# A change to a kernel

A Trainium2 kernel in raw Bass. Each change is traced through the code before it is run; then its result is given, and at the end why.

## The inputs

The reference program's inputs, by name, type and shape:

~~~text
L0_attn_x: float32 [8, 512, 256]
L0_attn_Wq: float32 [256, 256]
L0_attn_bq: float32 [256]
L0_attn_Wk: float32 [256, 256]
L0_attn_bk: float32 [256]
L0_attn_Wv: float32 [256, 256]
L0_attn_bv: float32 [256]
L0_ffn_gate_w: float32 [8, 256]
L0_ffn_gate_b: float32 [8]
L0_ffn_rms_w: float32 [8]
L0_ffn_w1: float32 [8, 256, 512]
L0_ffn_b1: float32 [8, 512]
L0_ffn_w2: float32 [8, 512, 256]
L0_ffn_b2: float32 [8, 256]
L1_attn_Wq: float32 [256, 16, 64]
L1_attn_Wkv_down: float32 [256, 64]
L1_attn_Wk_up: float32 [64, 16, 64]
L1_attn_Wv_up: float32 [64, 16, 64]
L1_attn_Wout: float32 [16, 64, 256]
L1_ffn_attention_mask: float32 [4, 1, 1024, 1024]
L1_ffn_position_ids: int32 [4, 1024]
L1_ffn_router_w: float32 [256, 1]
L1_ffn_router_b: float32 [1]
L1_ffn_wq: float32 [256, 256]
L1_ffn_wk: float32 [256, 256]
L1_ffn_wv: float32 [256, 256]
L1_ffn_wo: float32 [256, 256]
L1_ffn_w1: float32 [256, 1024]
L1_ffn_w2: float32 [1024, 256]
L1_ffn_ln1: float32 [256]
L1_ffn_ln2: float32 [256]
~~~

## The kernel

This version passes the check below. Parts that the changes do not touch are left out, as marked.

~~~python
from contextlib import ExitStack
import numpy as np
import concourse.bass as bass
from concourse import mybir
F32 = mybir.dt.float32
F16 = mybir.dt.float16
I32 = mybir.dt.int32
U32 = mybir.dt.uint32
ALU = mybir.AluOpType
ACT = mybir.ActivationFunctionType
AX = mybir.AxisListType
P = 128
BATCH, SEQ, D = 8, 512, 256
TILES = SEQ // P
KD = D // P
EXPERTS, EXPERT_HID = 8, 512
HID_TILES = EXPERTS * EXPERT_HID // P
HEADS, HEAD_DIM = 16, 16
# ... lines 19 to 22 left out
RSQRT_STEPS = 11
# ... lines 24 to 44 left out
def rsqrt_newton(dve, step, at, v, y, t):
    rsqrt_start(dve, step, at, v, y)
    for n in range(3):
        rsqrt_step(dve, step, at + 2 + 3 * n, v, y, t)
# ... lines 49 to 72 left out
def pool_variance(pool, step, at, stats, col, const, var, minus_half):
# ... lines 74 to 78 left out
    pool.tensor_tensor(squares, stats[:, :, 2], stats[:, :, 5], ALU.add).then_inc(step, 1)
# ... lines 80 to 85 left out
    pool.tensor_tensor(squares, squares, eps, ALU.add).then_inc(step, 1)
    pool.wait_ge(step, at + 8)
    pool.tensor_tensor(var, gap, squares, ALU.add).then_inc(step, 1)
    pool.wait_ge(step, at + 9)
    pool.tensor_tensor(minus_half, var, minus, ALU.mult).then_inc(step, 1)
def pool_newton(pool, step, at, const, minus_half, y, t):
    for n in range(3):
# ... lines 93 to 97 left out
        pool.tensor_tensor(t, t, const[:, 5, :], ALU.add).then_inc(step, 1)
# ... lines 99 to 110 left out
LATENT = 64
MLA_HEADS, MLA_DIM = 16, 64
# ... lines 113 to 125 left out
class LatentSources:
    def __init__(self, nc, stack, program, io):
        def sb(name, shape, dt=F32):
            return stack.enter_context(nc.sbuf_tensor(f"latent_{name}", shape, dt, side="right"))
        def sem(name):
            return program.enter_context(nc.semaphore(f"latent_{name}"))
# ... lines 132 to 137 left out
        self.down = sb("down", [P, KD, LATENT])
        self.k_in, self.v_in, self.q_in = sem("k_in"), sem("v_in"), sem("q_in")
        self.out_in, self.down_in = sem("out_in"), sem("down_in")
    def load(self, sp):
# ... lines 142 to 146 left out
        sp.dma_start(self.down[:, :, :], io["Wkv_down"].rearrange("(k p) c -> p k c", p=P)).then_inc(self.down_in, 16)
class RouterEarly:
# ... lines 149 to 151 left out
    def __init__(self, nc, stack):
        def sb(name, shape):
            return stack.enter_context(nc.sbuf_tensor(f"router_{name}", shape, F32))
# ... lines 155 to 174 left out
    def weigh(self, dve, step, at, x, col, scratch, slots):
        if at + col >= slots:
            dve.wait_ge(step, at + col - slots + 1)
# ... lines 178 to 181 left out
def expert_and_head_layers(nc, keep, x, ident, early, sources, io):
    with ExitStack() as ctx:
        def sb(name, shape, dt=F32):
            return ctx.enter_context(nc.sbuf_tensor(name, shape, dt))
        def sem(name):
            return keep.enter_context(nc.semaphore(name))
# ... lines 188 to 209 left out
        for e in range(EXPERTS):
# ... lines 211 to 213 left out
            rows = slice(e * EXPERT_HID // P, (e + 1) * EXPERT_HID // P)
            chunks.append((io["w2"][e].rearrange("(j p) d -> p j d", p=P), (EXPERT_HID // P, D),
                           w2_hi[:, rows, :], w2_lo[:, rows, :]))
        for w, lo, hi in ((io["Wq"], 0, D), (io["Wk"], D, 2 * D), (io["Wv"], 2 * D, QKV)):
# ... lines 218 to 230 left out
        def split_chunk_head(act, c):
# ... lines 232 to 237 left out
            act.activation(chunks[c][2], staged(c), ACT.Copy, scale=WS).then_inc(chunk_head, 1)
# ... lines 239 to 302 left out
        up_done = sem("up_done")
        gelu_done = sem("gelu_done")
        tail_done = sem("g_tail_done")
        down_done = sem("down_done")
# ... lines 307 to 331 left out
        HALF = TILES // 2
# ... lines 333 to 370 left out
        def pe_stage(pe, n, freed):
            odd, first, last_stage = n % 2, n == 0, n == STAGES - 1
            def up(ht):
                if ht == 0:
                    pe.wait_ge(y_split, 4 * (n + 1))
                if first and ht % (EXPERT_HID // P) == 0:
                    pe.wait_ge(chunk_tail, 2 * (ht // (EXPERT_HID // P) + 1))
                if not (first and ht < 4):
                    pe.wait_ge(gelu_done, 2 * (n * HID_TILES + ht - 3))
                cols = slice(ht * P, (ht + 1) * P)
                for k in range(KD):
                    last = split_matmul(pe, hid[:, ht % 4, :], w1_hi[:, k, cols], w1_lo[:, k, cols],
                                        y_hi[:, odd, k, :], y_lo[:, odd, k, :], k == 0, k == KD - 1)
                last.then_inc(up_done, 1)
            def down(ht):
                if ht == 0 and not first:
                    pe.wait_ge(acc_out, 2 * n)
                pe.wait_ge(tail_done, n * HID_TILES + ht + 1)
                for k in range(KD):
                    cols = slice(k * P, (k + 1) * P)
                    last = split_matmul(pe, acc[:, k, :], w2_hi[:, ht, cols], w2_lo[:, ht, cols],
                                        g_hi[:, ht % GBUF, :], g_lo[:, ht % GBUF, :],
                                        ht == 0, ht == HID_TILES - 1)
                last.then_inc(down_done, 1)
            for ht in range(AHEAD):
                up(ht)
            for ht in range(HID_TILES):
# ... lines 398 to 418 left out
                for b in range(BATCH):
                    if slot == z_slot[b] + 4:
                        pe.wait_ge(normed, TILES * (norm_of(0, b) + 1))
                        pe.wait_ge(*freed)
                        transpose_tiles(pe, y, turn, ident[:, :]).then_inc(z_turned, 1)
# ... lines 424 to 435 left out
                if ht == NEXT_AT and not last_stage:
                    pe.wait_ge(normed, TILES * (norm_of(1, n) + 1))
                    pe.wait_ge(*freed)
                    transpose_tiles(pe, y, turn, ident[:, :]).then_inc(y_turned, 1)
# ... lines 440 to 452 left out
        def copy_acc(act, n):
            act.wait_ge(down_done, n * HID_TILES)
# ... lines 455 to 457 left out
        def add_stage(dve, n, batch):
            dve.wait_ge(acc_turned, n)
            dve.wait_ge(gate_step, n * GATE_STEPS)
            for t in range(TILES):
                xt = x[:, batch, t, :]
                dve.scalar_tensor_tensor(xt, turn_rows[:, t, :], half_gain[:, t:t + 1], xt,
                                         ALU.mult, ALU.add).then_inc(x_added, 1)
# ... lines 465 to 468 left out
        def gate_norm(dve, n, part):
# ... lines 470 to 480 left out
            dve.tensor_reduce(ms, logit_sq[:, :, :], AX.X, ALU.add).then_inc(gate_step, 1)
            dve.wait_ge(gate_step, at + 4)
            dve.tensor_scalar(ms, ms, 1.0 / EXPERTS, F32_EPS, ALU.mult, ALU.add).then_inc(gate_step, 1)
# ... lines 484 to 496 left out
        def gate_gain(dve, n):
# ... lines 498 to 500 left out
            dve.tensor_reduce(s, logit[:, :, :], AX.X, ALU.add).then_inc(gate_step, 1)
            dve.wait_ge(gate_step, at + 1)
            dve.tensor_scalar(s, s, 1e-6, 1.0, ALU.mult, ALU.add).then_inc(gate_step, 1)
# ... lines 504 to 507 left out
        def split_turned(dve, hi, lo, turned, count, split, at):
            dve.wait_ge(turned, count)
            for k in range(KD):
                dve.tensor_copy(hi[:, k, :], turn[:, k, :]).then_inc(split, 1)
            dve.wait_ge(split, at + KD)
            for k in range(KD):
                dve.tensor_tensor(lo[:, k, :], turn[:, k, :], hi[:, k, :], ALU.subtract).then_inc(split, 1)
        def rows_qkv(dve, j, t):
            at = HEAD_STEPS * j + tile_at(t)
            dve.wait_ge(qkv_done, TILES * j + t + 1)
            dve.scalar_tensor_tensor(qk[:, :], turn[:, 0, :], 1.0 / WS, qkv_bias[:, 0:2 * D],
                                     ALU.mult, ALU.add).then_inc(head_step, 1)
            dve.scalar_tensor_tensor(v_rows[:, t, :].rearrange("p (d j) -> p d j", d=HEAD_DIM),
                                     turn[:, 1, 0:D].rearrange("p (d j) -> p d j", d=HEAD_DIM), 1.0 / WS,
                                     qkv_bias[:, 2 * D:QKV].rearrange("p (j d) -> p d j", d=HEAD_DIM),
                                     ALU.mult, ALU.add).then_inc(head_step, 1)
# ... lines 524 to 534 left out
            dve.tensor_tensor(out[:, :, :, 1], r[2], r[3], ALU.add).then_inc(head_step, 1)
        def rows_score(dve, j, t, g):
# ... lines 537 to 546 left out
            dve.tensor_reduce(score[:, row:row + GROUP, :], pr, AX.X, ALU.add).then_inc(head_step, 1)
        def half_rows(i):
            return slice(i * HALF * HEADS, (i + 1) * HALF * HEADS)
        def score_shift(dve, j, i):
            at = HEAD_STEPS * j + tile_at(HALF * (i + 1) - 1) + 16
            rows = half_rows(i)
            dve.wait_ge(head_step, at)
            dve.tensor_reduce(s_col[:, 0, rows], score[:, rows, :], AX.X, ALU.max).then_inc(head_step, 1)
# ... lines 555 to 558 left out
        def score_sum(dve, j, i):
            at = HEAD_STEPS * j + value_at(HALF * i) - 2
            rows = half_rows(i)
            dve.wait_ge(head_exp, 2 * j + i + 1)
            dve.tensor_reduce(s_col[:, 1, rows], score[:, rows, :], AX.X, ALU.add).then_inc(head_step, 1)
            dve.wait_ge(head_step, at + 1)
            dve.reciprocal(s_col[:, 2, rows], s_col[:, 1, rows]).then_inc(head_step, 1)
        def rows_values(dve, j, t, g):
# ... lines 567 to 575 left out
            dve.tensor_reduce(o_rows[:, t, g * GROUP * HEAD_DIM:(g + 1) * GROUP * HEAD_DIM].rearrange(
                "p (i d) -> p i d", d=HEAD_DIM), pr, AX.X, ALU.add).then_inc(head_step, 1)
        def add_attention(dve, j):
# ... lines 579 to 584 left out
            dve.tensor_tensor(x[:, j, :, :], x[:, j, :, :], o_rows[:, :, :], ALU.add).then_inc(head_step, 1)
# ... lines 586 to 599 left out
        def pool_stage(pool, n):
            first = n == 0
            for ht in range(HID_TILES):
                g = ht % GBUF
                pool.wait_ge(gelu_done, 2 * (n * HID_TILES + ht + 1))
                if not (first and ht < GBUF):
                    pool.wait_ge(down_done, n * HID_TILES + ht - GBUF + 1)
# ... lines 607 to 679 left out
        def act_stage(act, n):
# ... lines 681 to 683 left out
            for ht in range(HID_TILES):
                slot = n * HID_TILES + ht
                g = ht % GBUF
                act.wait_ge(up_done, n * HID_TILES + ht + 1)
                if not (first and ht < GBUF):
                    act.wait_ge(down_done, n * HID_TILES + ht - GBUF + 1)
# ... lines 690 to 700 left out
                for b in range(BATCH):
                    if due == z_slot[b] + 3:
                        apply_norm(act, norm_of(0, b), b)
                    if due == z_slot[b] + 5:
                        act.wait_ge(z_turned, b + 1)
                        for k in range(KD):
                            act.activation(z_hi[:, k, :], turn[:, k, :], ACT.Copy).then_inc(z_split, 1)
                    for i in range(2):
                        if due == piece_slot[b][SHIFT_PIECE[i]] + 3:
                            act.wait_ge(head_step, HEAD_STEPS * b + tile_at(HALF * (i + 1) - 1) + 18)
# ... lines 711 to 714 left out
                if ht == NEXT_AT + LAG + 1 and not last_stage:
                    act.wait_ge(y_turned, n + 2)
                    for k in range(KD):
                        act.activation(y_hi[:, 1 - odd, k, :], turn[:, k, :], ACT.Copy).then_inc(y_split, 1)
# ... lines 719 to 751 left out
        with nc.Block() as block:
            @block.tensor
            def _(pe):
                small_turns(pe)
                pe.wait_ge(normed, TILES)
                transpose_tiles(pe, y, turn, ident[:, :]).then_inc(y_turned, 1)
# ... lines 758 to 805 left out
ROWS = 64
TAKEN = ROWS - 1
PAIRS = BATCH // 2
ALL_TILES = BATCH * TILES
FFN = 1024
ROUTED_EXT = D + 4
SENTINEL = -3.0e38
MASK_FLOOR = -1.0e38
RMS_EPS = 1e-6
TWO_PI_PARTS = (6.28125, 0.0019350051879882812, 3.019916050561733e-07)
ROUND = 1.5 * 2.0 ** 23
class LatentWeights:
    def __init__(self, nc, stack):
        def sb(name, shape, dt=F32):
            return stack.enter_context(nc.sbuf_tensor(f"mla_{name}", shape, dt))
# ... lines 821 to 831 left out
class LatentFold:
    FIRST_BANK = 3
    def __init__(self, nc, stack, sem, ps, ident, sources, weights):
        def sb(name, shape, dt=F32):
            return stack.enter_context(nc.sbuf_tensor(f"fold_{name}", shape, dt))
        self.ps, self.ident, self.to = ps, ident, weights
        self.wq, self.wk, self.wv, self.wout = sources.wq, sources.wk, sources.wv, sources.wout
        self.down = sources.down
# ... lines 840 to 856 left out
        ps, first = self.ps, self.FIRST_BANK
# ... lines 858 to 877 left out
    def fold(self, pe, m):
# ... lines 879 to 883 left out
        for i in range(2):
            bank = self.bank(m, i)
            rows = slice(i * MLA_DIM, (i + 1) * MLA_DIM)
# ... lines 887 to 892 left out
    def turned_copies(self, act):
        for i, w in enumerate((self.wk_t, self.wv_t)):
            act.wait_ge(self.turned, i + 1)
            act.activation(w[:, :, :].rearrange("p m c -> p (m c)"), self.ps[:, self.FIRST_BANK + i, :],
                           ACT.Copy).then_inc(self.turn_out, 1)
        for n in range(4):
            act.wait_ge(self.turned, n + 3)
            act.activation(self.wq_t[:, 2 * n:2 * n + 2, :].rearrange("p m d -> p (m d)"),
                           self.ps[:, self.FIRST_BANK + (2, 3, 4, 0)[n], :], ACT.Copy).then_inc(self.turn_out, 1)
    def folded_copies(self, act, m):
# ... lines 903 to 905 left out
        for i in range(2):
            rows = slice(i * LATENT, (i + 1) * LATENT)
# ... lines 908 to 910 left out
    def constants(self, pool):
# ... lines 912 to 931 left out
        pool.tensor_scalar(self.down[:, :, :], self.down[:, :, :], WS, None, ALU.mult).then_inc(self.down_step, 1)
        pool.wait_ge(self.down_step, 1)
        for i in range(2):
            pool.tensor_copy(to.down_hi[:, :, i, :], self.down[:, :, :]).then_inc(self.down_step, 1)
# ... lines 936 to 948 left out
def routed_layer(nc, keep, tag, x, ident, early, io, out=None, sources=None, latent=None):
    with ExitStack() as ctx:
        def sb(name, shape, dt=F32):
            return ctx.enter_context(nc.sbuf_tensor(f"{tag}_{name}", shape, dt))
        def sem(name):
            return keep.enter_context(nc.semaphore(f"{tag}_{name}"))
        ps = ctx.enter_context(nc.psum_tensor(f"{tag}_ps", [P, 8, 512], F32))
        y = sb("y", [P, BATCH, TILES, ROUTED_EXT])
        one_hot = sb("one_hot", [P, PAIRS, TILES, 2, ROWS])
        slot_hot = sb("slot_hot", [P, PAIRS, TILES, P], F16)
        stay = sb("stay", [P, TILES, BATCH])
        xs = sb("xs", [P, PAIRS, ROUTED_EXT])
# ... lines 961 to 963 left out
        w1 = sb("w1", [P, KD, FFN])
        w2 = sb("w2", [P, FFN // P, D])
        ln1 = sb("ln1", [P, D])
        ln2 = sb("ln2", [P, D])
# ... lines 968 to 970 left out
        with ExitStack() as part:
            def tmp(name, shape, dt=F32):
                return part.enter_context(nc.sbuf_tensor(f"{tag}_{name}", shape, dt))
            def tsem(name):
                return keep.enter_context(nc.semaphore(f"{tag}_{name}"))
# ... lines 976 to 991 left out
            fold = LatentFold(nc, part, tsem, ps, ident, sources, latent) if latent is not None else None
# ... lines 993 to 999 left out
            with nc.Block() as block:
                @block.sync
                def _(sp):
# ... lines 1003 to 1005 left out
                    sp.dma_start(w1[:, :, :], io["w1"].rearrange("(k p) n -> p k n", p=P)).then_inc(weights_in, 16)
                    sp.dma_start(w2[:, :, :], io["w2"].rearrange("(f p) n -> p f n", p=P)).then_inc(weights_in, 16)
                    sp.dma_start(ln1[:, :], io["ln1"].partition_broadcast(P)).then_inc(weights_in, 16)
                    sp.dma_start(ln2[:, :], io["ln2"].partition_broadcast(P)).then_inc(weights_in, 16)
# ... lines 1010 to 1026 left out
                def _(dve):
# ... lines 1028 to 1036 left out
                    dve.tensor_scalar(flat_w, flat_w, early.bias[:, 0:1], None, ALU.add).then_inc(weigh_step, 1)
# ... lines 1038 to 1072 left out
                    dve.tensor_tensor_scan(cum, ones_row, taken, 0.0, ALU.mult, ALU.add).then_inc(pick_step, 1)
# ... lines 1074 to 1076 left out
                    dve.tensor_scalar(slot, slot, -1.0, None, ALU.add).then_inc(pick_step, 1)
# ... lines 1078 to 1082 left out
                def _(pe):
                    pe.transpose(ps[:, 1, 0:16], early.pos_rows_f[:, :], ident[0:16, 0:16]).then_inc(cols_turned, 1)
# ... lines 1085 to 1087 left out
                    for t in range(TILES):
                        last = pe.transpose(ps[0:BATCH, 0, t * P:(t + 1) * P], w_col[:, :, t], ident[:, :])
                    last.then_inc(rows_turned, 1)
                    if fold is not None:
                        for m in range(FOLDS_EARLY):
                            fold.fold(pe, m)
                    pe.wait_ge(pick_step, 2 + 2 * (ROWS // 8) + 9)
                    for i, r in ((0, 5), (1, 3)):
                        for t in range(TILES):
                            at = 64 * i + t * BATCH
                            last = pe.transpose(ps[:, 2, at:at + BATCH], row[:, r, t * P:(t + 1) * P],
                                                ident[0:BATCH, 0:BATCH])
                    last.then_inc(cols_turned, 1)
                    if fold is not None:
# ... lines 1102 to 1104 left out
                def _(act):
                    if fold is not None:
                        fold.turned_copies(act)
                    for b in range(BATCH):
                        if b == early.BATCHES:
                            act.wait_ge(norm_step, COLUMNS_AT)
                        if fold is not None and b >= BATCH - FOLDS_EARLY:
                            fold.folded_copies(act, b - BATCH + FOLDS_EARLY)
                        for t in range(TILES):
                            col = TILES * b + t
                            act.activation(y[:, b, t, 0:D], x[:, b, t, :], ACT.Identity, bias=shift[:, col:col + 1],
                                           scale=rstd[:, col:col + 1])
                    if fold is not None:
# ... lines 1118 to 1124 left out
        h_t = sb("h_t", [P, KD, PAIRS * P])
        col = sb("col", [P, 4, PAIRS])
# ... lines 1127 to 1133 left out
        s = sb("s", [P, 2, HEADS, ROWS])
# ... lines 1135 to 1138 left out
        x1 = sb("x1", [P, PAIRS, D])
        gel = qk_t[:, :, :, :].rearrange("p r a n -> p (r a n)").rearrange("p (f n) -> p f n", f=FFN // P)
        proc = s[:, 0, :, :].rearrange("p h c -> p (h c)").rearrange("p (r d) -> p r d", r=PAIRS)
        proc_hi = sb("proc_hi", [P, PAIRS, D], F16)
        proc_lo = sb("proc_lo", [P, PAIRS, D], F16)
# ... lines 1144 to 1153 left out
        rms_step = sem("rms_step")
        h_turned = sem("h_turned")
        h_out = sem("h_out")
# ... lines 1157 to 1166 left out
        s_step = sem("s_step")
# ... lines 1168 to 1174 left out
        ot_out = sem("ot_out")
        wo_done = sem("wo_done")
        x1_out = sem("x1_out")
        up_done = sem("up_done")
        gel_out = sem("gel_out")
        down_done = sem("down_done")
        proc_step = sem("proc_step")
        put_done = sem("put_done")
# ... lines 1183 to 1201 stand in the diff
            n = PAIRS * HEAD_DIM // 2
            a, k, r = ang[:, 0, :], ang[:, 1, :], ang[:, 2:4, :]
            dve.tensor_tensor(a.rearrange("p (r i) -> p r i", r=PAIRS),
                              xs[:, :, D + 1:D + 2].to_broadcast([P, PAIRS, HEAD_DIM // 2]),
                              inv_freq[:, :].unsqueeze(1).to_broadcast([P, PAIRS, HEAD_DIM // 2]),
                              ALU.mult).then_inc(ang_step, 1)
            at = 1
            for i, quarter in enumerate((0.0, 0.25)):
                dve.wait_ge(ang_step, at)
                dve.tensor_scalar(k, a, float(1.0 / (2.0 * np.pi)), quarter, ALU.mult, ALU.add).then_inc(ang_step, 1)
                dve.wait_ge(ang_step, at + 1)
                dve.tensor_scalar(k, k, ROUND, None, ALU.add).then_inc(ang_step, 1)
                dve.wait_ge(ang_step, at + 2)
                dve.tensor_scalar(k, k, ROUND, None, ALU.subtract).then_inc(ang_step, 1)
                src = a
                for m, part in enumerate(TWO_PI_PARTS):
                    dve.wait_ge(ang_step, at + 3 + m)
                    dve.scalar_tensor_tensor(r[:, i, :], k, -part, src, ALU.mult, ALU.add).then_inc(ang_step, 1)
                    src = r[:, i, :]
                dve.wait_ge(ang_step, at + 6)
                dve.tensor_scalar(r[:, i, :], r[:, i, :], float(np.pi / 2) * i, float(np.float32(np.pi)) * (1 - 1e-7),
                                  ALU.add, ALU.min).then_inc(ang_step, 1)
                dve.wait_ge(ang_step, at + 7)
                dve.tensor_scalar(r[:, i, :], r[:, i, :], -float(np.float32(np.pi)) * (1 - 1e-7), None,
                                  ALU.max).then_inc(ang_step, 1)
                at += 8
        ANG_STEPS = 1 + 16
        QK_BANK = (3, 4, 5, 6)
# ... lines 1230 to 1236 stand in the diff
                    last = pe.matmul(ps[i * ROWS:(i + 1) * ROWS, 3 + pr, 0:ROUTED_EXT],
                                     one_hot[:, pr, t, i, :], y[:, 2 * pr + i, t, :],
                                     start=(t == 0), stop=(t == TILES - 1))
            last.then_inc(gathered, 1)
        def turn_hot(pe, pr):
            for t in range(TILES):
                last = pe.transpose(ps[:, (7, 0)[pr % 2], t * P:(t + 1) * P],
                                    one_hot[:, pr, t, :, :].rearrange("p i r -> p (i r)"), ident[:, :])
            last.then_inc(hot_turned, 1)
        def project_values(pe, pr):
            for k in range(KD):
                last = pe.matmul(ps[:, V_BANK[pr], (pr % 2) * D:(pr % 2 + 1) * D], h_t[:, k, pr * P:(pr + 1) * P],
                                 wqkv[:, k, 2 * D:QKV], start=(k == 0), stop=(k == KD - 1))
            last.then_inc(v_done, 1)
        def project_qk(pe, pr):
            for k in range(KD):
                last = pe.matmul(ps[:, QK_BANK[pr], :], h_t[:, k, pr * P:(pr + 1) * P], wqkv[:, k, 0:2 * D],
                                 start=(k == 0), stop=(k == KD - 1))
            last.then_inc(qk_done, 1)
        def turn_mask(pe, pr):
# ... lines 1257 to 1259 left out
            for t in range(TILES):
                last = pe.transpose(ps[:, 1, t * P:(t + 1) * P], mask_rows[:, pr, t * P:(t + 1) * P], ident[:, :])
# ... lines 1262 to 1271 left out
        def turn_qk(pe, pr):
# ... lines 1273 to 1279 left out
            for a in range(2):
                for m in range(BLOCKS):
                    last = pe.transpose(ps[:, TURN_BANK[pr][a], m * P:(m + 1) * P],
                                        qk[:, pr % 2, a, m, :, :].rearrange("p c d -> p (c d)"), ident[:, :])
            last.then_inc(qk_turned, 1)
        def scores(pe, pr):
            if pr == 0:
                pe.wait_ge(rot_step, 8 * PAIRS)
            else:
                pe.wait_ge(s_step, 6 * (pr - 1) + 4)
            pe.wait_ge(qkt_out, 2 * (pr + 1))
            for m in range(BLOCKS):
                for i in range(2):
                    toks = slice(i * ROWS, (i + 1) * ROWS)
                    for c in range(4):
                        rows = slice(32 * c, 32 * c + HEAD_DIM)
                        last = pe.matmul(ps[toks, S_BANK + c, m * ROWS:(m + 1) * ROWS],
                                         qk_t[rows, pr, m, toks], qk_t[rows, pr, BLOCKS + m, toks],
                                         start=True, stop=True)
            last.then_inc(s_done, 1)
        def turn_p(pe, pr):
# ... lines 1301 to 1303 left out
            else:
                pe.wait_ge(x1_out, pr - 1)
            for m in range(8):
                last = pe.transpose(ps[:, TURN_BANK[pr][m // 4], (m % 4) * P:(m % 4 + 1) * P],
                                    s[:, pr % 2, 2 * m:2 * m + 2, :].rearrange("p h c -> p (h c)"), ident[:, :])
            last.then_inc(p_turned, 1)
        def values(pe, pr):
            pe.wait_ge(p_out, 2 * (pr + 1))
            for i in range(2):
                for m in range(8):
                    last = pe.matmul(ps[i * ROWS:(i + 1) * ROWS, TURN_BANK[pr][0], m * 32:(m + 1) * 32],
                                     p_t[:, pr % 2, m, i * ROWS:(i + 1) * ROWS],
# ... lines 1316 to 1318 left out
        def turn_o(pe, pr):
            pe.wait_ge(o_out, pr + 1)
            for k in range(KD):
                last = pe.transpose(ps[:, TURN_BANK[pr][1], k * P:(k + 1) * P], o[:, pr % 2, k * P:(k + 1) * P], ident[:, :])
            last.then_inc(o_turned, 1)
        def project(pe, pr):
            pe.wait_ge(ot_out, pr + 1)
            for k in range(KD):
# ... lines 1327 to 1332 stand in the diff
            src = ps[:, QK_BANK[pr], :].rearrange("p (h two i) -> p h two i", two=2, i=half)
            cos = rope[:, 1, pr, :].unsqueeze(1).to_broadcast(wide)
            sin = rope[:, 0, pr, :].unsqueeze(1).to_broadcast(wide)
            r = [rot[:, m, :].rearrange("p (h i) -> p h i", i=half) for m in range(4)]
            dve.wait_ge(qk_done, pr + 1)
            if pr > 0:
                dve.wait_ge(rot_step, 8 * pr)
            if pr >= 2:
                dve.wait_ge(qk_turned, pr - 1)
            for m, (a, table) in enumerate(((0, cos), (1, sin), (0, sin), (1, cos))):
                dve.tensor_tensor(r[m], src[:, :, a, :], table, ALU.mult).then_inc(rot_step, 1)
            dve.wait_ge(rot_step, 8 * pr + 4)
            for a in range(2):
                own = slice(a * HEADS, (a + 1) * HEADS)
# ... lines 1347 to 1349 left out
                dve.tensor_tensor(out[:, :, :, half:2 * half], parts[2], parts[3], ALU.add).then_inc(rot_step, 1)
# ... lines 1351 to 1354 left out
        def mask_own(dve, pr):
            dve.wait_ge(mask_picked, pr + 1)
            for i in range(2):
                own = slice(i * ROWS, (i + 1) * ROWS)
                dve.tensor_copy(mask_sel[own, pr, :], ps[own, 2, own]).then_inc(mask_done, 1)
        def softmax_shift(dve, pr):
            at = 6 * pr
            sv, mx = s[:, pr % 2, :, :], s_col[:, pr % 2, 0, :]
            dve.wait_ge(s_done, pr + 1)
            if pr >= 2:
                dve.wait_ge(p_turned, pr - 1)
            for c in range(4):
                dve.scalar_tensor_tensor(sv[:, c * BLOCKS:(c + 1) * BLOCKS, :],
                                         ps[:, S_BANK + c, 0:BLOCKS * ROWS].rearrange("p (h c) -> p h c", c=ROWS), 0.25,
                                         mask_sel[:, pr, :].unsqueeze(1).to_broadcast([P, BLOCKS, ROWS]),
                                         ALU.mult, ALU.add).then_inc(s_step, 1)
            dve.wait_ge(s_step, at + 4)
            dve.tensor_reduce(mx, sv, AX.X, ALU.max).then_inc(s_step, 1)
            dve.wait_ge(s_step, at + 5)
            dve.tensor_scalar(mx, mx, -1.0, None, ALU.mult).then_inc(s_step, 1)
        def divide(dve, pr):
            total, inv = (s_col[:, pr % 2, m, :] for m in (1, 2))
            dve.wait_ge(s_exp, pr + 1)
            dve.reciprocal(inv, total).then_inc(sum_step, 1)
            dve.wait_ge(o_done, pr + 1)
            dve.wait_ge(sum_step, pr + 1)
            dve.tensor_tensor(o[:, pr % 2, :].rearrange("p (h d) -> p h d", d=HEAD_DIM),
                              ps[:, TURN_BANK[pr][0], 0:D].rearrange("p (h d) -> p h d", d=HEAD_DIM),
                              inv.unsqueeze(2).to_broadcast([P, HEADS, HEAD_DIM]),
                              ALU.mult).then_inc(o_out, 1)
        def add_selected(dve, pr):
            dve.wait_ge(wo_done, pr + 1)
            dve.tensor_tensor(x1[:, pr, :], ps[:, TURN_BANK[pr][0], D:2 * D], xs[:, pr, 0:D], ALU.add).then_inc(x1_out, 1)
        with nc.Block() as block:
# ... lines 1389 to 1396 left out
                                            in_offset=bass.IndirectOffsetOnAxis(ap=mask_idx[:, pr:pr + 1], axis=0)
                                            ).then_inc(mask_in[pr], 16)
            @block.sync
            def _(sp):
                if out is not None:
                    for b in range(BATCH):
                        sp.wait_ge(put_out, b + 1)
                        sp.dma_start(out[b].rearrange("(t p) d -> p t d", p=P), x[:, b]).then_inc(x_out, 16)
# ... lines 1405 to 1412 stand in the diff
                    last.then_inc(h_turned, 1)
                for pr in range(PAIRS):
                    pe.wait_ge(hot_step, 2 * (pr + 1))
                    select(pe, pr)
                for pr in range(PAIRS):
# ... lines 1418 to 1424 stand in the diff
                for pr in range(PAIRS):
                    project_values(pe, pr)
                for piece, pr in ((project_qk, 0), (turn_mask, 0), (project_qk, 1), (pick_mask, 0), (turn_mask, 1),
                                  (project_qk, 2), (pick_mask, 1), (turn_mask, 2), (project_qk, 3), (turn_qk, 0),
# ... lines 1429 to 1466 stand in the diff
                    dve.tensor_tensor(one_hot[:, b // 2, :, b % 2, :],
                                      iota_row[:, :].unsqueeze(1).to_broadcast([P, TILES, ROWS]),
                                      slot_col[:, :, b:b + 1].to_broadcast([P, TILES, ROWS]),
                                      ALU.is_equal).then_inc(hot_step, 1)
                for pr in range(PAIRS):
                    dve.wait_ge(gathered, pr + 1)
                    dve.tensor_copy(xs[:, pr, :], ps[:, 3 + pr, 0:ROUTED_EXT]).then_inc(sel_out, 1)
# ... lines 1474 to 1482 stand in the diff
                for piece, pr in ((mask_floor, 0), (rotate, 0), (mask_own, 0), (mask_floor, 1), (rotate, 1),
                                  (mask_own, 1), (mask_floor, 2), (mask_own, 2), (mask_floor, 3), (rotate, 2),
                                  (mask_own, 3), (rotate, 3)):
                    piece(dve, pr)
                dve.wait_ge(mask_done, 2 * PAIRS)
# ... lines 1488 to 1510 stand in the diff
                    dve.wait_ge(proc_step, 4 * pr + 2)
                    dve.tensor_copy(proc_hi[:, pr, :], proc[:, pr, :]).then_inc(proc_step, 1)
# ... lines 1513 to 1532 stand in the diff
                                   ps[:, (7, 0)[pr % 2], :], ACT.Copy).then_inc(hot_out, 1)
                def value_blocks(pr):
                    act.wait_ge(v_done, 2 * (pr // 2 + 1))
                    for i in range(2):
                        own = ps[i * ROWS:(i + 1) * ROWS, V_BANK[pr], (pr % 2) * D:(pr % 2 + 1) * D].rearrange(
                            "p (m h d) -> p m h d", m=8, h=2)
                        for c in range(2):
                            act.activation(v_blk[c * ROWS:(c + 1) * ROWS, 2 * pr + i, :, c, :], own[:, :, c, :],
                                           ACT.Copy).then_inc(v_out, 1)
                def qk_copy(pr):
                    act.wait_ge(qk_turned, pr + 1)
                    for a in range(2):
                        act.activation(qk_t[:, pr, a * BLOCKS:(a + 1) * BLOCKS, :].rearrange("p m n -> p (m n)"),
                                       ps[:, TURN_BANK[pr][a], :], ACT.Copy).then_inc(qkt_out, 1)
                def exponential(pr):
                    act.wait_ge(s_step, 6 * (pr + 1))
# ... lines 1549 to 1553 left out
                def p_copy(pr):
                    act.wait_ge(p_turned, pr + 1)
                    for m in range(2):
                        act.activation(p_t[:, pr % 2, 4 * m:4 * m + 4, :].rearrange("p m n -> p (m n)"),
                                       ps[:, TURN_BANK[pr][m], :], ACT.Copy).then_inc(p_out, 1)
                def o_copy(pr):
                    act.wait_ge(o_turned, pr + 1)
                    act.activation(o_t[:, pr % 2, :, :].rearrange("p k n -> p (k n)"), ps[:, TURN_BANK[pr][1], 0:D],
# ... lines 1562 to 1568 stand in the diff
                act.wait_ge(zeroed, 1)
                for pr in range(PAIRS):
# ... lines 1571 to 1582 stand in the diff
            return ctx.enter_context(nc.sbuf_tensor(f"mla_{name}", shape, dt))
        def sem(name):
            return keep.enter_context(nc.semaphore(f"mla_{name}"))
        ps = ctx.enter_context(nc.psum_tensor("mla_ps", [P, 8, 512], F32))
        a_hi, a_lo, b_hi, b_lo = latent.a_hi, latent.a_lo, latent.b_hi, latent.b_lo
        down_hi, down_lo = latent.down_hi, latent.down_lo
        ident_b, block_q, block_k = latent.ident_b, latent.block_q, latent.block_k
        spread, norm_const = latent.spread, latent.norm_const
# ... lines 1591 to 1667 left out
        def stream(engine, step):
# ... lines 1669 to 1671 left out
            with engine.Fori(0, (BATCH - 2) // 2) as two:
                for i in range(2):
                    for h in range(H):
                        step(engine, 2 * two + (1 + i), (1 + i) % 2, h)
# ... lines 1676 to 1689 left out
        def tensor_step(pe, b, slot, h):
# ... lines 1691 to 1763 left out
            if exists(b):
# ... lines 1765 to 1773 left out
                for t in range(TILES):
                    out = ps[:, own_bank, t * P:]
                    cols = slice(KEY_AT[t], KEY_AT[t] + SEQ - t * P)
                    hi, lo = p_hi[:, h % 2, cols], p_lo[:, h % 2, cols]
# ... lines 1778 to 1845 left out
        def vector_step(dve, b, slot, h):
# ... lines 1847 to 1858 left out
            if exists(before) and OUTPUT_AT <= h < OUTPUT_AT + TILES:
# ... lines 1860 to 1862 left out
                dve.scalar_tensor_tensor(xt, ps[:, other_bank, 0:D], 1.0 / WS, xt, ALU.mult,
                                         ALU.add).then_inc(x_added, 1)
# ... lines 1865 to 1902 left out
            if exists(after) and h == VALUE_AT:
                dve.wait_ge(lat_turned, after + 1)
                src = ps[:, 6, :].rearrange("p (t c) -> p t c", t=TILES)[:, :, 0:LATENT]
                dve.tensor_copy(val_hi[:, 1 - slot, :, 0:LATENT], src).then_inc(val_out, 1)
# ... lines 1907 to 1931 left out
        def scalar_step(act, b, slot, h):
# ... lines 1933 to 1939 left out
            if exists(after) and h in TURN_AT:
                k = TURN_AT.index(h)
                act.wait_ge(y_turned, KD * after + k + 1)
                act.activation(y_hi[:, 1 - slot, k, :], ps[:, 6, :], ACT.Copy).then_inc(y_split, 1)
            if exists(before) and SPREAD_AT <= h < SPREAD_AT + MLA_PAIRS:
                m = h - SPREAD_AT
                act.wait_ge(scaled, MLA_PAIRS * before + m + 1)
                act.activation(o_hi[:, m, :], o[:, 1 - slot, m, :], ACT.Copy).then_inc(o_head, 1)
            if exists(b):
# ... lines 1949 to 1952 left out
                rows = slice((h % 2) * LATENT, (h % 2 + 1) * LATENT)
                act.activation(sum_row[:, i, :], ps[LATENT:LATENT + 1, own_bank, :], ACT.Copy).then_inc(pv_out, 1)
                act.activation(o[rows, slot, h // 2, :], ps[0:LATENT, own_bank, :], ACT.Copy).then_inc(pv_out, 1)
# ... lines 1956 to 2014 left out
def macaron_kernel(nc, io, out):
    with ExitStack() as ctx:
        x = ctx.enter_context(nc.sbuf_tensor("x", [P, BATCH, TILES, D], F32))
        ident = ctx.enter_context(nc.sbuf_tensor("ident", [P, P], F32))
        early = RouterEarly(nc, ctx)
        ident_set = ctx.enter_context(nc.semaphore("ident_set"))
        with nc.Block() as block:
            @block.gpsimd
            def _(pool):
                pool.memset(ident[:, :], 0.0).then_inc(ident_set, 1)
# ... lines 2025 to 2075 left out
~~~

## The check

Each version is built for the chip and then run in the instruction-level simulator with its race detector on. The run must end, and the outputs must be finite and agree with the reference within bounds. A version can fail by a data race, a semaphore race, a deadlock, NaN or inf, wrong values, a read of memory that it has not written, or a refusal by the build. The simulator fills memory that was never written with NaN and refuses most reads of bytes that still belong to an earlier tile.

## Change 1, to the kernel above

~~~diff
--- before.py
+++ after.py
@@ -1183,19 +1183,23 @@
         passed = sem("passed")
         x_out = sem("x_out")
         put_out = sem("put_out")
+        HALF = PAIRS // 2
+        HALF_COLS = HALF * P
         RMS_STEPS = 2 * PAIRS + 1 + RSQRT_STEPS + PAIRS
-        def rms_square(dve, call, pr, src):
-            at = call * RMS_STEPS + 2 * pr
+        HALF_STEPS = 2 * HALF + 1 + RSQRT_STEPS + HALF
+        def half_at(a):
+            return RMS_STEPS + a * HALF_STEPS
+        def rms_square(dve, at, pr, src):
             dve.tensor_tensor(sq[:, pr, :], src[:, pr, :], src[:, pr, :], ALU.mult).then_inc(rms_step, 1)
             dve.wait_ge(rms_step, at + 1)
             dve.tensor_reduce(col[:, 0, pr:pr + 1], sq[:, pr, :], AX.X, ALU.add).then_inc(rms_step, 1)
-        def rms_scale(dve, call, src, gain):
-            at = call * RMS_STEPS + 2 * PAIRS
+        def rms_scale(dve, at, lo, hi, src, gain):
+            c = [col[:, i, lo:hi] for i in range(3)]
             dve.wait_ge(rms_step, at)
-            dve.tensor_scalar(col[:, 0, :], col[:, 0, :], 1.0 / D, RMS_EPS, ALU.mult, ALU.add).then_inc(rms_step, 1)
-            rsqrt_newton(dve, rms_step, at + 1, col[:, 0, :], col[:, 1, :], col[:, 2, :])
+            dve.tensor_scalar(c[0], c[0], 1.0 / D, RMS_EPS, ALU.mult, ALU.add).then_inc(rms_step, 1)
+            rsqrt_newton(dve, rms_step, at + 1, c[0], c[1], c[2])
             dve.wait_ge(rms_step, at + 1 + RSQRT_STEPS)
-            for pr in range(PAIRS):
+            for pr in range(lo, hi):
                 dve.scalar_tensor_tensor(h[:, pr, :], src[:, pr, :], col[:, 1, pr:pr + 1], gain[:, :],
                                          ALU.mult, ALU.mult).then_inc(rms_step, 1)
         def angles(dve):
@@ -1230,7 +1234,13 @@
         V_BANK = (7, 7, 0, 0)
         TURN_BANK = ((7, 0), (1, 2), (7, 0), (1, 2))
         S_BANK = 3
-        PUT_BANK = (2, 4, 6, 0)
+        H_BANK, UP_BANK, DOWN_BANK = (3, 2), ((4, 5, 3), (0, 1, 2)), (6, 7)
+        PUT_BANK = (3, 5, 3, 5, 0, 3, 5, 0)
+        PUT_FREE = (0, 0, 1, 2, 0, 3, 4, 5)
+        def up_slot(a, f):
+            return ps[:, UP_BANK[a][f % 3], 0:HALF_COLS]
+        def half_cols(a):
+            return slice(a * HALF_COLS, (a + 1) * HALF_COLS)
         def select(pe, pr):
             for i in range(2):
                 for t in range(TILES):
@@ -1327,6 +1337,43 @@
                 last = pe.matmul(ps[:, TURN_BANK[pr][0], D:2 * D], o_t[:, pr % 2, k, :], wo[:, k, :],
                                  start=(k == 0), stop=(k == KD - 1))
             last.then_inc(wo_done, 1)
+        def turn_half(pe, a):
+            pe.wait_ge(rms_step, half_at(a + 1))
+            if a == 0:
+                pe.wait_ge(s_step, 6 * (PAIRS - 1) + 4)
+            for k in range(KD):
+                for i in range(HALF):
+                    at = k * HALF_COLS + i * P
+                    last = pe.transpose(ps[:, H_BANK[a], at:at + P], h[:, HALF * a + i, k * P:(k + 1) * P], ident[:, :])
+            last.then_inc(h_turned, 1)
+        def up(pe, a, part):
+            pe.wait_ge(h_out, KD + KD * (a + 1))
+            for f in range(4 * part, 4 * part + 4):
+                if f >= 3:
+                    pe.wait_ge(gel_out, FFN // P * a + f - 2)
+                for k in range(KD):
+                    last = pe.matmul(up_slot(a, f), w1[:, k, f * P:(f + 1) * P], h_t[:, k, half_cols(a)],
+                                     start=(k == 0), stop=(k == KD - 1))
+                last.then_inc(up_done, 1)
+        def down(pe, a, i):
+            for f in range(FFN // P):
+                if i == 0:
+                    pe.wait_ge(gel_out, FFN // P * a + f + 1)
+                pr = HALF * a + i
+                last = pe.matmul(ps[:, DOWN_BANK[a], i * D:(i + 1) * D], gel[:, f, pr * P:(pr + 1) * P],
+                                 w2[:, f, :], start=(f == 0), stop=(f == FFN // P - 1))
+            last.then_inc(down_done, 1)
+        def put(pe, b):
+            pr, i = b // 2, b % 2
+            pe.wait_ge(proc_step, 4 * max(pr + 1, HALF * (pr // HALF + 1) if i == 1 else 0))
+            if PUT_FREE[b] > 0:
+                pe.wait_ge(put_out, PUT_FREE[b])
+            rows = slice(i * ROWS, (i + 1) * ROWS)
+            for t in range(TILES):
+                out = ps[:, PUT_BANK[b] + t // 2, (t % 2) * D:(t % 2 + 1) * D]
+                pe.matmul(out, slot_hot[rows, pr, t, :], proc_hi[rows, pr, :], start=True, stop=False)
+                last = pe.matmul(out, slot_hot[rows, pr, t, :], proc_lo[rows, pr, :], start=False, stop=True)
+            last.then_inc(put_done, 1)
         def rotate(dve, pr):
             half = HEAD_DIM // 2
             wide = [P, 2 * HEADS, half]
@@ -1405,8 +1452,8 @@
                     sp.wait_ge(x_out, 16 * BATCH)
             @block.tensor
             def _(pe):
-                def turn_h(call, count):
-                    pe.wait_ge(rms_step, count)
+                def turn_h():
+                    pe.wait_ge(rms_step, RMS_STEPS)
                     for k in range(KD):
                         for pr in range(PAIRS):
                             last = pe.transpose(ps[:, 1 + k, pr * P:(pr + 1) * P], h[:, pr, k * P:(k + 1) * P], ident[:, :])
@@ -1418,7 +1465,7 @@
                     if pr >= 2:
                         pe.wait_ge(hot_out, pr - 1)
                     turn_hot(pe, pr)
-                turn_h(0, RMS_STEPS)
+                turn_h()
                 pe.wait_ge(h_out, 2)
                 pe.wait_ge(weights_in, 16 * 9)
                 pe.wait_ge(hot_out, PAIRS)
@@ -1429,38 +1476,26 @@
                                   (pick_mask, 2), (turn_mask, 3), (pick_mask, 3), (turn_qk, 1), (turn_qk, 2),
                                   (scores, 0), (turn_qk, 3), (scores, 1), (turn_p, 0), (values, 0), (scores, 2),
                                   (turn_p, 1), (turn_o, 0), (values, 1), (project, 0), (scores, 3), (turn_o, 1),
-                                  (turn_p, 2), (project, 1), (values, 2), (turn_p, 3), (turn_o, 2), (values, 3),
-                                  (project, 2), (turn_o, 3), (project, 3)):
+                                  (turn_p, 2), (project, 1), (values, 2), (turn_half, 0), (turn_p, 3), (turn_o, 2),
+                                  (values, 3)):
                     piece(pe, pr)
-                turn_h(1, 2 * RMS_STEPS)
-                pe.wait_ge(h_out, 4)
-                for f in range(FFN // P):
-                    if f >= 4:
-                        pe.wait_ge(gel_out, f - 3)
-                    for k in range(KD):
-                        last = pe.matmul(ps[:, 2 + f % 4, :], w1[:, k, f * P:(f + 1) * P], h_t[:, k, :],
-                                         start=(k == 0), stop=(k == KD - 1))
-                    last.then_inc(up_done, 1)
-                for pr in range(PAIRS):
-                    for f in range(FFN // P):
-                        if pr == 0:
-                            pe.wait_ge(gel_out, f + 1)
-                        last = pe.matmul(ps[:, (6, 7, 0, 1)[pr], 0:D], gel[:, f, pr * P:(pr + 1) * P],
-                                         w2[:, f, :], start=(f == 0), stop=(f == FFN // P - 1))
-                    last.then_inc(down_done, 1)
-                for b in range(BATCH):
-                    pr, i = b // 2, b % 2
-                    pe.wait_ge(proc_step, 4 * max(pr + 1, 2 if b == 2 else 0))
-                    if b == 3:
-                        pe.wait_ge(proc_step, 4 * PAIRS)
-                    if b >= 4:
-                        pe.wait_ge(put_out, b - 3)
-                    rows = slice(i * ROWS, (i + 1) * ROWS)
-                    for t in range(TILES):
-                        out = ps[:, PUT_BANK[b % 4] + t // 2, (t % 2) * D:(t % 2 + 1) * D]
-                        pe.matmul(out, slot_hot[rows, pr, t, :], proc_hi[rows, pr, :], start=True, stop=False)
-                        last = pe.matmul(out, slot_hot[rows, pr, t, :], proc_lo[rows, pr, :], start=False, stop=True)
-                    last.then_inc(put_done, 1)
+                up(pe, 0, 0)
+                project(pe, 2)
+                turn_o(pe, 3)
+                up(pe, 0, 1)
+                project(pe, 3)
+                down(pe, 0, 0)
+                down(pe, 0, 1)
+                turn_half(pe, 1)
+                up(pe, 1, 0)
+                up(pe, 1, 1)
+                put(pe, 0)
+                put(pe, 1)
+                down(pe, 1, 0)
+                put(pe, 2)
+                down(pe, 1, 1)
+                for b in range(3, BATCH):
+                    put(pe, b)
             @block.vector
             def _(dve):
                 for b in range(BATCH):
@@ -1474,9 +1509,9 @@
                     dve.tensor_scalar(mask_idx[:, pr:pr + 1], ps[:, 3 + pr, D + 2:D + 3], 2.0, None,
                                       ALU.mult).then_inc(sel_out, 1)
                     dve.wait_ge(sel_out, 2 * pr + 1)
-                    rms_square(dve, 0, pr, xs[:, :, 0:D])
+                    rms_square(dve, 2 * pr, pr, xs[:, :, 0:D])
                 dve.wait_ge(weights_in, 16 * 9)
-                rms_scale(dve, 0, xs[:, :, 0:D], ln1)
+                rms_scale(dve, 2 * PAIRS, 0, PAIRS, xs[:, :, 0:D], ln1)
                 angles(dve)
                 dve.wait_ge(sin_done, 1)
                 dve.wait_ge(zeroed, 2)
@@ -1488,23 +1523,21 @@
                 dve.memset(mask_sel[:, :, TAKEN:ROWS], SENTINEL).then_inc(mask_done, 1)
                 dve.wait_ge(mask_done, 2 * PAIRS + 1)
                 dve.wait_ge(rot_step, 8 * PAIRS)
-                for piece, pr in ((softmax_shift, 0), (softmax_shift, 1), (divide, 0), (softmax_shift, 2),
-                                  (divide, 1), (add_selected, 0), (softmax_shift, 3), (add_selected, 1),
-                                  (divide, 2), (divide, 3), (add_selected, 2), (add_selected, 3)):
-                    piece(dve, pr)
-                    if piece is add_selected:
-                        dve.wait_ge(x1_out, pr + 1)
-                        rms_square(dve, 1, pr, x1)
-                rms_scale(dve, 1, x1, ln2)
-                for b in range(BATCH):
+                def add_and_square(pr):
+                    add_selected(dve, pr)
+                    dve.wait_ge(x1_out, pr + 1)
+                    rms_square(dve, half_at(pr // HALF) + 2 * (pr % HALF), pr, x1)
+                def scale_half(a):
+                    rms_scale(dve, half_at(a) + 2 * HALF, HALF * a, HALF * (a + 1), x1, ln2)
+                def pass_by(b):
                     for t in range(TILES):
                         xt = x[:, b, t, :]
                         dve.scalar_tensor_tensor(xt, y[:, b, t, 0:D], stay[:, t, b:b + 1], xt,
                                                  ALU.mult, ALU.add).then_inc(passed, 1)
-                for pr in range(PAIRS):
-                    dve.wait_ge(down_done, pr + 1)
-                    dve.tensor_tensor(proc[:, pr, :], ps[:, (6, 7, 0, 1)[pr], 0:D], x1[:, pr, :],
-                                      ALU.add).then_inc(proc_step, 1)
+                def processed(pr):
+                    dve.wait_ge(down_done, HALF * (pr // HALF + 1))
+                    dve.tensor_tensor(proc[:, pr, :], ps[:, DOWN_BANK[pr // HALF], (pr % HALF) * D:(pr % HALF + 1) * D],
+                                      x1[:, pr, :], ALU.add).then_inc(proc_step, 1)
                     dve.wait_ge(proc_step, 4 * pr + 1)
                     dve.tensor_scalar(proc[:, pr, :], proc[:, pr, :], xs[:, pr, D:D + 1], None,
                                       ALU.mult).then_inc(proc_step, 1)
@@ -1513,20 +1546,59 @@
                     dve.wait_ge(proc_step, 4 * pr + 3)
                     dve.tensor_tensor(proc_lo[:, pr, :], proc[:, pr, :], proc_hi[:, pr, :],
                                       ALU.subtract).then_inc(proc_step, 1)
-                for b in range(BATCH):
+                def put_back(b):
                     dve.wait_ge(put_done, b + 1)
                     dve.wait_ge(passed, TILES * (b + 1))
-                    two = PUT_BANK[b % 4]
+                    two = PUT_BANK[b]
                     dve.scalar_tensor_tensor(x[:, b, :, :].rearrange("p t d -> p (t d)"),
                                              ps[:, two:two + 2, :].rearrange("p a n -> p (a n)"), 0.5,
                                              x[:, b, :, :].rearrange("p t d -> p (t d)"),
                                              ALU.mult, ALU.add).then_inc(put_out, 1)
+                softmax_shift(dve, 0)
+                softmax_shift(dve, 1)
+                divide(dve, 0)
+                softmax_shift(dve, 2)
+                divide(dve, 1)
+                add_and_square(0)
+                softmax_shift(dve, 3)
+                add_and_square(1)
+                scale_half(0)
+                divide(dve, 2)
+                pass_by(0)
+                divide(dve, 3)
+                add_and_square(2)
+                add_and_square(3)
+                scale_half(1)
+                for b in (1, 2, 3):
+                    pass_by(b)
+                processed(0)
+                processed(1)
+                put_back(0)
+                put_back(1)
+                pass_by(4)
+                pass_by(5)
+                put_back(2)
+                pass_by(6)
+                pass_by(7)
+                processed(2)
+                processed(3)
+                for b in range(3, BATCH):
+                    put_back(b)
             @block.scalar
             def _(act):
-                def h_copy(call):
-                    act.wait_ge(h_turned, call + 1)
+                def h_copy():
+                    act.wait_ge(h_turned, 1)
                     for k in range(KD):
                         act.activation(h_t[:, k, :], ps[:, 1 + k, :], ACT.Copy).then_inc(h_out, 1)
+                def half_copy(a):
+                    act.wait_ge(h_turned, 2 + a)
+                    for k in range(KD):
+                        act.activation(h_t[:, k, half_cols(a)], ps[:, H_BANK[a], half_cols(k)],
+                                       ACT.Copy).then_inc(h_out, 1)
+                def gelu(a, part):
+                    for f in range(4 * part, 4 * part + 4):
+                        act.wait_ge(up_done, FFN // P * a + f + 1)
+                        act.activation(gel[:, f, half_cols(a)], up_slot(a, f), ACT.Gelu_apprx_tanh).then_inc(gel_out, 1)
                 def hot_copy(pr):
                     act.wait_ge(hot_turned, pr + 1)
                     act.activation(slot_hot[:, pr, :, :].rearrange("p t n -> p (t n)"),
@@ -1562,7 +1634,7 @@
                                    ACT.Copy).then_inc(ot_out, 1)
                 for pr in range(PAIRS):
                     hot_copy(pr)
-                h_copy(0)
+                h_copy()
                 act.wait_ge(ang_step, ANG_STEPS)
                 act.activation(rope[:, :, :, :].rearrange("p c r i -> p (c r i)"),
                                ang[:, 2:4, :].rearrange("p c n -> p (c n)"), ACT.Sin).then_inc(sin_done, 1)
@@ -1571,12 +1643,14 @@
                     value_blocks(pr)
                 for piece, pr in ((qk_copy, 0), (qk_copy, 1), (qk_copy, 2), (exponential, 0), (qk_copy, 3), (p_copy, 0),
                                   (exponential, 1), (p_copy, 1), (o_copy, 0), (exponential, 2), (o_copy, 1),
-                                  (p_copy, 2), (exponential, 3), (p_copy, 3), (o_copy, 2), (o_copy, 3)):
+                                  (p_copy, 2), (exponential, 3), (half_copy, 0), (p_copy, 3), (o_copy, 2)):
                     piece(pr)
-                h_copy(1)
-                for f in range(FFN // P):
-                    act.wait_ge(up_done, f + 1)
-                    act.activation(gel[:, f, :], ps[:, 2 + f % 4, :], ACT.Gelu_apprx_tanh).then_inc(gel_out, 1)
+                gelu(0, 0)
+                o_copy(3)
+                gelu(0, 1)
+                half_copy(1)
+                gelu(1, 0)
+                gelu(1, 1)
 def latent_attention_layer(nc, keep, x, ident, early, latent):
     with ExitStack() as ctx:
         def sb(name, shape, dt=F32):
~~~

### Trace

1. Inventory, in the diff's order.
- Hunk 1183: adds `HALF`=2, `HALF_COLS`=256, `HALF_STEPS` and `half_at`. The rms helpers take an explicit `at` and a column range of `col`; `rms_step` counts change.
- Hunk 1230: PSUM bank map becomes H (3, 2), UP (4,5,3)/(0,1,2), DOWN (6, 7), with eight-entry `PUT_BANK` and `PUT_FREE`.
- Hunk 1327: new PE helpers `turn_half`, `up`, `down`, `put`.
- Hunks 1405 to 1429: `turn_h` loses its arguments; the PE tail is reordered by half.
- Hunks 1474 to 1513: DVE tail reordered; `processed` reads half-bank slots; `pass_by(0)` moves early.
- Scalar hunks: `half_copy` and `gelu` by half; `o_copy(3)` sits between the two gelu parts.

2. `rms_step` counts. `RMS_STEPS` = 8+1+11+4 = 24 and `HALF_STEPS` = 4+1+11+2 = 18, so `half_at` gives 24, 42, 60. First call: squares start at 0, 2, 4, 6, scale at 8, and it ends at 24, which `turn_h` awaits. Half 0: squares at 24 and 26. Scale at 28 raises 29, Newton ends at 40 (`at + 1 + RSQRT_STEPS` = 40), and two gains give 42. Half 1: 42, 44, scale at 46, end at 60. `turn_half` waits 42 and 60. All exact.

3. Does half 1 disturb half 0's data? `col[:, i, lo:hi]` and `h[:, pr, :]` are separate by pair. The definitions of `h` and `sq` are left out, so an alias there cannot be tested. The printed rows show no conflict.

4. First trip of the new bank use: `turn_half(0)` writes bank 3. Earlier user: scores of pair 3, banks 3 to 6. `pe.wait_ge(s_step, 6 * (PAIRS - 1) + 4)` is 22, the fourth PSUM read of `softmax_shift(3)`. That also frees banks 4, 5 and 6. `half_copy(0)` waits `h_turned` 2, reads `half_cols(k)` of bank 3 (0:256, then 256:512), matching `at = k * HALF_COLS + i * P`, and leaves `h_out` at 4. `up(0, 0)` waits 2+2 = 4, so its f=2 write of bank 3 follows the copy.

5. Up slots. f=3 waits `gel_out` 1 and reuses f=0's bank 4; f=7 waits 5 and reuses f=4's bank 5. For a=1, f=3 waits 9 and f=7 waits 13. Each awaited gelu is the slot's last reader. `gelu` waits `8a + f + 1` on `up_done`, matching PE.

6. `gel` aliases `qk_t`: is `qk_t` still read? Its last reader is `scores(3)`, earlier on PE than the first `up_done`; the Trainium skill's TensorE page says matmuls complete in program order. Half 1's gelu writes columns 256:512 while `down(0, …)` reads 0:256, so those bytes differ. `h_t` splits the same way.

7. Attention tail banks. `turn_o(2)` waits `o_out` 3, so divide 2 has left bank 7. `project(2)` writes bank 7 after `ot_out` 3, which also means bank 0 has been read. `values(3)` writes bank 1 after `p_out` 8. `turn_o(3)` writes bank 2 after `o_out` 4, with `p_copy(3)` finished. `project(3)` writes bank 1 after `ot_out` 4; divide 3's read there ended before `o_out` 4. Meanwhile `up(0, …)` keeps to 3, 4, 5.

8. Can this interleaving lock?
- ACT: `exponential(3)`, `half_copy(0)`, `p_copy(3)`, `o_copy(2)`, `gelu(0,0)`, `o_copy(3)`, `gelu(0,1)`.
- PE: `turn_half(0)`, `turn_p(3)`, `turn_o(2)`, `values(3)`, `up(0,0)`, `project(2)`, `turn_o(3)`, `up(0,1)`.
- `turn_half(0)` needs DVE's `scale_half(0)`, whose projects 0 and 1 were issued earlier.
- `up(0,0)` needs only `gel_out` 1, available after `o_copy(2)`.
- `o_copy(3)` needs `turn_o(3)`, which needs `divide(3)`. DVE reaches that after `divide(2)` and `pass_by(0)`, and `values(3)` precedes both ups.
- `up(0,1)` f=7 needs gelu f=4, behind `o_copy(3)`, whose turn PE has already issued.

No cycle here.

9. `turn_half(1)` writes bank 2. Its last reader is `o_copy(3)`, and `project(3)` waited `ot_out` 4. The wait for 60 implies `add_selected(2)` and `(3)` have read banks 7 and 1. `half_copy(1)` gives `h_out` 6, which `up(1, …)` awaits (2+4). Its banks are then free: 0 since `ot_out` 3, 1 by `rms_step` 60, 2 by `h_out` 6.

10. Down banks. The two groups in bank 6 run one after the other, so the second `start` clears bits only of a finished group and keeps its data, as the Trainium skill's PSUM page states. Does DVE read bank 6 between them? `dve.wait_ge(down_done, HALF * (pr // HALF + 1))` is 2 for pairs 0 and 1, and 4 for pairs 2 and 3, so a read starts only after both groups. Bank 7 behaves likewise.

11. Put table, every b.
- b=0: banks 3,4, `proc_step` 4; gelu readers passed with `gel_out` 8 in `down(0,0)`.
- b=1: banks 5,6, `proc_step` 4·max(1,2) = 8, so both reads of bank 6 are over.
- b=2: banks 3,4, `put_out` 1. b=3: banks 5,6, `put_out` 2.
- b=4: banks 0,1, `proc_step` 12; gelu 1 readers passed with `gel_out` 16 in `down(1,0)`.
- b=5: banks 3,4, `put_out` 3 (from b=2), `proc_step` 16.
- b=6: banks 5,6, `put_out` 4. b=7: banks 0,1, `put_out` 5.

`put_back` uses the same `PUT_BANK[b]`, in b order, and the output DMA waits `put_out` b+1.

12. Tail cycle test. DVE `put_back(2)` precedes `processed(2)`. PE `put(2)` follows `down(1,0)` and needs only `proc_step` 8 and `put_out` 1, both already due. `down(1,1)` then brings `down_done` to 4 with no DVE wait. `put(3)` needs `put_out` 2, and `put(4)` needs 12 from `processed(2)`. `gelu(1, …)` waits on PE only. It drains.

13. `passed`: `put_back(0)` and `(1)` wait 4 and 8 with 16 posted; `put_back(2)` waits 12 with 24 posted; the rest have 32. Does early `pass_by(0)` read something not ready? It reads `y`, `stay` and `x`. The writes of `y` are printed in the earlier block; the writer of `stay` is in left-out lines. It changes only `x[:, 0]`, which the printed rows of this block read only in `put_back` and the output DMA.

14. `proc` is `s[:, 0]`, while late `turn_p(3)` reads slot 1. `turn_p(2)` read slot 0 before `down_done` 2. `proc_hi`/`proc_lo` for a pair are complete at 4(pr+1). New operands are fp32 transposes and matmuls of 256 columns inside one bank; ACT writes SBUF. The local `out` in `put` shadows only there, and no allocation is added.

15. Weighing: no printed line yields a fault. The riskiest new access is `put(1)` over bank 6 while DVE may still read down results, closed by `HALF * (pr // HALF + 1) if i == 1`. Remaining doubt lies in the unseen definitions of `h` and `sq` and the unseen writer of `stay`; `h` and `stay` are now touched earlier. The forecast is a pass.

Verdict before the run: it passes the check (chance of passing: 86 in 100).

### Result

The version passed the check.

## Why change 1 passed

A near version failed with a data race:

~~~text
PsumBankConflict: PSUM bank conflict (core 0): Activation READ(routed1_ps) and the earlier PE WRITE(routed1_ps) both use PSUM bank 4, partitions 0-31, and nothing orders them: the earlier instruction is PE instruction #7484 and engine Activation is only synchronized with PE instructions through #7482.
Prior Instruction I-16862 :  PE Matmult out=[dt.float32@routed1_ps_set+2304:[[4096, 128], [1, 256]]] in=[dt.float32@routed1_h_t_set+512:[[1024, 128], [1, 256]], dt.float32@routed1_w1_set+1152:[[2048, 128], [1, 128]]] start_tensor_calc=False stop_tensor_calc=True tile_size=(128, 128) tile_position=(0, 0)  update:S[routed1_up_done]++1
[cut]
~~~

From that version to this one:

~~~diff
--- before.py
+++ after.py
@@ -1235,9 +1235,9 @@
         TURN_BANK = ((7, 0), (1, 2), (7, 0), (1, 2))
         S_BANK = 3
-        H_BANK, UP_BANK, DOWN_BANK = (3, 2), (4, 0), (6, 7)
+        H_BANK, UP_BANK, DOWN_BANK = (3, 2), ((4, 5, 3), (0, 1, 2)), (6, 7)
         PUT_BANK = (3, 5, 3, 5, 0, 3, 5, 0)
         PUT_FREE = (0, 0, 1, 2, 0, 3, 4, 5)
         def up_slot(a, f):
-            return ps[:, UP_BANK[a] + f % 4 // 2, f % 2 * HALF_COLS:(f % 2 + 1) * HALF_COLS]
+            return ps[:, UP_BANK[a][f % 3], 0:HALF_COLS]
         def half_cols(a):
             return slice(a * HALF_COLS, (a + 1) * HALF_COLS)
@@ -1350,6 +1350,6 @@
             pe.wait_ge(h_out, KD + KD * (a + 1))
             for f in range(4 * part, 4 * part + 4):
-                if f >= 4:
-                    pe.wait_ge(gel_out, FFN // P * a + f - 3)
+                if f >= 3:
+                    pe.wait_ge(gel_out, FFN // P * a + f - 2)
                 for k in range(KD):
                     last = pe.matmul(up_slot(a, f), w1[:, k, f * P:(f + 1) * P], h_t[:, k, half_cols(a)],
@@ -1536,5 +1536,5 @@
                                                  ALU.mult, ALU.add).then_inc(passed, 1)
                 def processed(pr):
-                    dve.wait_ge(down_done, pr + 1)
+                    dve.wait_ge(down_done, HALF * (pr // HALF + 1))
                     dve.tensor_tensor(proc[:, pr, :], ps[:, DOWN_BANK[pr // HALF], (pr % HALF) * D:(pr % HALF + 1) * D],
                                       x1[:, pr, :], ALU.add).then_inc(proc_step, 1)
~~~

Gelu is where it could most easily break: PE fills the next hidden tile while ACT still reads the last one. `up_slot` gives each tile a bank of its own, `UP_BANK[a][f % 3]`. For half 0, f=0, 1, 2 use banks 4, 5, 3, and f=3 returns to bank 4 only after `gel_out` 1.

The near version packed two tiles into a bank with `f % 4 // 2`. The printed PE write starts at element 2304 = 4·512 + 256, with weights at 1152 = 1024 + 128: tile f=1, k=1, half 0, in bank 4. The message does not print the ACT instruction; likely it is the gelu of f=0, which waits `up_done` 1 and is ordered only through PE #7482, while the write is #7484. The columns are disjoint, but the rule, in the message and in the Trainium skill's PSUM page, goes by bank and 32-partition quadrant.

The down pass carries the same risk, since two groups share bank 6 or 7. `dve.wait_ge(down_done, HALF * (pr // HALF + 1))` holds DVE until both are written. The near version's `pr + 1` would let DVE read pair 0 while PE writes pair 1; no message reports that pair (not run).

On a chip. No chip run of this version is shown, and a pass in the simulator leaves that open.

The trace in hindsight. The forecast was right. Step 10 decided the down banks by asking whether DVE reads between two groups. Step 5 covered the up banks only as slot reuse (f=3 after `gel_out` 1, f=7 after 5). It never said that the gelu of f runs beside the up matmuls of f+1, which is safe only because their banks differ.

One step has false words. Step 8: "`up(0,0)` needs only `gel_out` 1"; it also waits `h_out` 4, which `half_copy(0)` supplies earlier on ACT, so the order still drains.

Steps 3 and 13 rested on left-out definitions of `h`, `sq` and the writer of `stay`; the run shows no fault from them in the simulator.

To carry over. When a PSUM pipeline is split into smaller pieces, check that what PE writes next shares no bank and quadrant with what ACT or DVE may still be reading, even where the columns are disjoint. A wait that guards only the reuse of a slot does not cover its neighbour in the same bank.
